# Group loop: the second payload copy moves from the vector engine to the scalar engine, and the row-destination column moves next to the scatter positions

A Trainium2 kernel in raw Bass, reviewed for correctness before it was run.

## The reference

~~~python
import numpy as np
import jax
import jax.numpy as jnp
def _softmax(x, axis=-1):
    return jax.nn.softmax(x, axis=axis)
def _gelu(x):
    return jax.nn.gelu(x, approximate=True)
def _silu(x):
    return jax.nn.silu(x)
def _sigmoid(x):
    return jax.nn.sigmoid(x)
def _layernorm(x, axis=-1, eps=1e-05):
    m = jnp.mean(x, axis=axis, keepdims=True)
    v = jnp.var(x, axis=axis, keepdims=True)
    return (x - m) / jnp.sqrt(v + eps)
def _scatter_add(tgt, idx, src, axis=0):
    return tgt.at[idx].add(src)
def _segment_sum(src, seg, n):
    return jax.ops.segment_sum(src, seg, n)
kernel_name = 'mk_adj_ffn_d1_adj_r2_bff4db'
def setup_inputs(seed: int=0):
    np.random.seed(seed)
    _w = jnp.asarray
    def _rec_inputs():
        import jax
        import jax.numpy as jnp
        _gk = jax.random.key(seed)
        x = -0.0002928 + 1 * jax.random.normal(jax.random.fold_in(_gk, 1), (64, 128, 128), jnp.float32)
        _w = (1.0 + jnp.arange(128, dtype=jnp.float32)) ** (-0.5)
        _w = _w / _w.mean()
        _pij = jnp.clip(0.03125 * _w[:, None] * _w[None, :], 0.0, 1.0)
        _a = jax.random.uniform(jax.random.fold_in(_gk, 2), (64, 128, 128)) < _pij
        adj = _a.astype(jnp.int32)
        return (x, adj)
    x, adj = _rec_inputs()
    def _L0_gnn_setup():
        import jax, jax.numpy as jnp
        import numpy as np
        ALPHA = 0.2
        NEG_BIG = -9000000000000000.0
        key = jax.random.key(seed)
        k1, k2, k3, k4 = jax.random.split(key, 4)
        B, N, Fin, Fout = (8, 1024, 128, 128)
        h = jax.random.normal(k1, (B, N, Fin), dtype=jnp.float32)
        adj = jax.random.randint(k2, (B, N, N), 0, 2, dtype=jnp.int32)
        gain = 1.414
        limW = gain * np.sqrt(6.0 / (Fin + Fout))
        W = jax.random.uniform(k3, (Fin, Fout), dtype=jnp.float32, minval=-limW, maxval=limW)
        lima = gain * np.sqrt(6.0 / (2 * Fout + 1))
        a = jax.random.uniform(k4, (2 * Fout, 1), dtype=jnp.float32, minval=-lima, maxval=lima)
        return {'h': h, 'adj': adj, 'W': W, 'a': a}
    _L0_gnn_all = _L0_gnn_setup()
    _L0_gnn_in = {k: v for k, v in _L0_gnn_all.items() if k in ('W', 'a')}
    del _L0_gnn_all
    def _L0_ffn_setup():
        import jax, jax.numpy as jnp
        import numpy as np
        D_MODEL = 128
        N_EXPERTS = 16
        HIDDEN = 256
        SCALE = 0.02
        key = jax.random.key(seed)
        ks = jax.random.split(key, 5)
        x = jax.random.normal(ks[0], (4, 4096, D_MODEL), dtype=jnp.float32)
        gate_w = jax.random.normal(ks[1], (D_MODEL, N_EXPERTS), dtype=jnp.float32) * SCALE
        gate_b = jnp.zeros((N_EXPERTS,), dtype=jnp.float32)
        w1 = jax.random.normal(ks[2], (N_EXPERTS, D_MODEL, HIDDEN), dtype=jnp.float32) * SCALE
        w2 = jax.random.normal(ks[3], (N_EXPERTS, D_MODEL, HIDDEN), dtype=jnp.float32) * SCALE
        w3 = jax.random.normal(ks[4], (N_EXPERTS, HIDDEN, D_MODEL), dtype=jnp.float32) * SCALE
        return {'x': x, 'gate_w': gate_w, 'gate_b': gate_b, 'w1': w1, 'w2': w2, 'w3': w3}
    _L0_ffn_all = _L0_ffn_setup()
    _L0_ffn_in = {k: v for k, v in _L0_ffn_all.items() if k in ('gate_w', 'gate_b', 'w1', 'w2', 'w3')}
    del _L0_ffn_all
    return {'x': x, 'adj': adj, 'L0_gnn_W': _L0_gnn_in['W'], 'L0_gnn_a': _L0_gnn_in['a'], 'L0_ffn_gate_w': _L0_ffn_in['gate_w'], 'L0_ffn_gate_b': _L0_ffn_in['gate_b'], 'L0_ffn_w1': _L0_ffn_in['w1'], 'L0_ffn_w2': _L0_ffn_in['w2'], 'L0_ffn_w3': _L0_ffn_in['w3']}
def reference(x, adj, L0_gnn_W, L0_gnn_a, L0_ffn_gate_w, L0_ffn_gate_b, L0_ffn_w1, L0_ffn_w2, L0_ffn_w3):
    import jax
    import jax.numpy as jnp
    def _L0_gnn_ref(h, adj, W, a):
        import jax, jax.numpy as jnp
        import numpy as np
        ALPHA = 0.2
        NEG_BIG = -9000000000000000.0
        Wh = jnp.matmul(h, W)
        Fout = W.shape[1]
        a1 = a[:Fout, 0]
        a2 = a[Fout:, 0]
        s1 = jnp.einsum('bnf,f->bn', Wh, a1)
        s2 = jnp.einsum('bnf,f->bn', Wh, a2)
        e = jax.nn.leaky_relu(s1[:, :, None] + s2[:, None, :], negative_slope=ALPHA)
        masked = jnp.where(adj > 0, e, jnp.full_like(e, NEG_BIG))
        attention = jax.nn.softmax(masked, axis=2)
        h_prime = jnp.matmul(attention, Wh)
        return jax.nn.elu(h_prime)
    def _L0_ffn_ref(x, gate_w, gate_b, w1, w2, w3):
        import jax, jax.numpy as jnp
        import numpy as np
        D_MODEL = 128
        N_EXPERTS = 16
        HIDDEN = 256
        SCALE = 0.02
        n_experts = w1.shape[0]
        logits = jnp.einsum('bsd,de->bse', x, gate_w) + gate_b
        probs = jax.nn.softmax(logits, axis=-1)
        top_probs, top_idx = jax.lax.top_k(probs, 2)
        top_probs = top_probs / jnp.sum(top_probs, axis=-1, keepdims=True)
        dispatch = jnp.sum(jax.nn.one_hot(top_idx, n_experts, dtype=x.dtype) * top_probs[..., None], axis=-2)
        h1 = jnp.einsum('bsd,edh->bseh', x, w1)
        h2 = jnp.einsum('bsd,edh->bseh', x, w2)
        hidden = jax.nn.silu(h1) * h2
        expert_out = jnp.einsum('bseh,eho->bseo', hidden, w3)
        return jnp.einsum('bseo,bse->bso', expert_out, dispatch)
    x = x + _L0_gnn_ref(_layernorm(x, axis=-1), adj, L0_gnn_W, L0_gnn_a)
    x = x + _L0_ffn_ref(_layernorm(x, axis=-1), L0_ffn_gate_w, L0_ffn_gate_b, L0_ffn_w1, L0_ffn_w2, L0_ffn_w3)
    return x
_drawn_inputs = setup_inputs
def setup_inputs(seed=0):
    import zlib
    import numpy as np
    out = dict(_drawn_inputs(seed))
    spreads = {'L0_ffn_gate_b': (0.0, 0.8)}
    factors = {'L0_ffn_gate_w': 8.0, 'L0_ffn_w1': 8.0, 'L0_ffn_w2': 8.0, 'L0_ffn_w3': 8.0}
    for name, (base, spread) in spreads.items():
        noise = np.random.default_rng([zlib.crc32(name.encode()), seed]).standard_normal(out[name].shape)
        drawn = base * np.exp(spread * noise) if base else spread * noise
        out[name] = jnp.asarray(drawn.astype(out[name].dtype))
    for name, factor in factors.items():
        out[name] = (out[name] * factor).astype(out[name].dtype)
    return out
~~~

## The kernel before

This version passed the check below.

Parts that the change does not touch are left out, as marked.

~~~python
from contextlib import ExitStack
import concourse.bass as bass
from concourse import mybir
F32 = mybir.dt.float32
F32R = mybir.dt.float32r
F16 = mybir.dt.float16
BF16 = mybir.dt.bfloat16
I32 = mybir.dt.int32
U32 = mybir.dt.uint32
ALU = mybir.AluOpType
ACT = mybir.ActivationFunctionType
AX_X = mybir.AxisListType.X
P = 128
EPS = 1e-5
ALPHA = 0.2
NEG_BIG = -9000000000000000.0
def gnn_moe_kernel(nc, x, adj, gnn_w, gnn_a, gate_w, gate_b, w1, w2, w3, out):
    B, N, D = x.shape
    E, _, H = w1.shape
    assert N == P and D == P and H == 2 * P and E == 16
    Q = 4
    GROUPS = B // Q
    TOKENS = B * N
    K = 2
    REGION = TOKENS + P
    assert REGION % P == 0
    NOWHERE = K * TOKENS
    ROW = D + 4
    U = 12
    TILES = -(-(K * TOKENS // P + E - 1) // U) * U
    COUNT_BASE = REGION // P
    rows_dram = nc.dram_tensor("dispatched_rows", [E * REGION + P, ROW], F32).ap()
    result_dram = nc.dram_tensor("expert_results", [K * TOKENS, D], F32).ap()
    ctx = ExitStack()
    with ctx:
        def sb(name, shape, dt):
            return ctx.enter_context(nc.sbuf_tensor(name, shape, dt))
        def sem(name):
            return ctx.enter_context(nc.semaphore(name))
        bank = [ctx.enter_context(nc.psum_tensor(f"bank{i}", [P, 512], F32)) for i in range(8)]
# ... lines 41 to 43 left out
        W = 4 * H
# ... lines 45 to 52 left out
        expert_no = sb("expert_no", [P, E], F32)
        dest_all = sb("dest_all", [P, K, B], I32)
        eps_col = sb("eps_col", [P, 1], F32)
        zero_rows = sb("zero_rows", [P, ROW], F32)
# ... lines 57 to 64 left out
        bias_row = sb("bias_row", [1, Q, E], F32)
        adj_s = sb("adj_s", [P, 2, Q * N], I32)
        mask = sb("mask", [P, 2, Q * N], BF16)
        x_stats = sb("x_stats", [P, Q, 6], F32)
# ... lines 69 to 88 left out
        pre = sb("pre", [P, Q * D], F32)
        pay = sb("pay", [P, 2, K, Q, ROW], F32)
        h2T = sb("h2T", [P, Q * N], F32)
        logits = sb("logits", [P, Q, E], F32)
# ... lines 93 to 100 left out
        pos_f = sb("pos_f", [P, K, Q], F32)
        pos = sb("pos", [P, 2, K, Q], I32)
        gate = sb("gate", [P, K, B], F32)
        exp_gap = sb("exp_gap", [P, B], F32)
        gden = sb("gden", [P, B], F32)
        end_f = sb("end_f", [P, E], F32)
        end_i = sb("end_i", [P, E], I32)
        cnt_i = sb("cnt_i", [P, E], I32)
        ntile_i = sb("ntile_i", [P, E], I32)
        ntile_f = sb("ntile_f", [P, E], F32)
        ones_e = sb("ones_e", [P, E], F32)
# ... lines 112 to 117 left out
        tab3 = sb("tab3", [P, 2, U], F32)
        table_e = sb("table_e", [U, P], I32)
        table_r = sb("table_r", [U, P], I32)
        rows = sb("rows", [P, U, ROW], F32)
        xT_hi = sb("xT_hi", [P, 2, P], F32R)
# ... lines 123 to 127 left out
        S = 4
        assert S * K * Q * D == E * 2 * D
        res = w3s[:, :].rearrange("p (s k n) -> p s k n", s=S, k=K)
        X_STARTS = [0, 1, 3]
        X_COUNTS = [1, 2, GROUPS - 3]
# ... lines 133 to 137 left out
        w3_in = sem("w3_in")
        scattered = [[sem(f"scattered{i}_{k}") for k in range(K)] for i in range(2)]
        filled = sem("filled")
        rows_in = [sem(f"rows_in{i}") for i in range(U)]
# ... lines 142 to 170 left out
        x2_done = sem("x2_done")
        pay0_done = sem("pay0_done")
        pay1_done = sem("pay1_done")
        h2T_done = sem("h2T_done")
        h2T_copied = sem("h2T_copied")
# ... lines 176 to 218 left out
        def wait(eng, s, value):
            if not isinstance(value, int) or value > 0:
                eng.wait_ge(s, value)
        def wait_apart(eng, *counts):
            counts = [(s, n if isinstance(n, int) else eng.to_reg(n)) for s, n in counts]
            eng.wait_ge(pool_const, 2)
            for s, n in counts:
                wait(eng, s, n)
        def valid(n, end):
            return not isinstance(n, int) or 0 <= n < end
        def iterations(eng, body):
            for it in range(-2, 4):
# ... lines 231 to 248 left out
        def tile_at(trip, j, ahead):
            trip, j = trip + (j + ahead) // U, (j + ahead) % U
            return trip * U + j, trip, j
        def slot_sent(g, slot):
            return 8 * Q * (g - slot)
        def cols(t, g, n=Q * D):
            return t[:, bass.ds(g * n, n)]
        def fill_up(eng, first, end):
            ends = [eng.alloc_register(f"end{e}") for e in range(first, end)]
            eng.wait_ge(end_done, 1)
            eng.reg_load(ends, end_i[0:1, first:end])
            for reg in ends:
                row = eng.snap(reg, donate=True, min_val=0, max_val=E * REGION - P)
                eng.dma_start(rows_dram[bass.ds(row, P), :], zero_rows[:, :]).then_inc(filled, 16)
        block = ctx.enter_context(nc.Block())
        @block.sync
        def _(sp):
# ... lines 266 to 270 left out
            def load_weights(e, slot):
                wait(sp, w12_lo_done, e - 1)
                for w, column in ((w1, 0), (w2, H)):
                    sp.dma_start(w12[:, slot, column:column + H],
                                 w[bass.ds(e, 1), :, :].rearrange("e d h -> (e d) h")).then_inc(w12_in[slot], 16)
                sp.dma_start(w3s[:, bass.ds(e * (2 * D), 2 * D)].rearrange("p (c d) -> p c d", c=2),
                             w3[bass.ds(e, 1), :, :].rearrange("e (c p) d -> p (e c) d", c=2)).then_inc(w3_in, 16)
            def load_adj(g, slot):
                wait(sp, mask_done, g - 1)
                sp.dma_start(adj_s[:, slot, :].rearrange("p (q m) -> p q m", q=Q),
                             adj_v[:, bass.ds(g * Q, Q), :]).then_inc(adj_in[slot], 16)
            load_x(0)
            sp.dma_start(gw[:, :], gnn_w).then_inc(gnn_in, 16)
# ... lines 284 to 304 left out
            fill_up(sp, 0, E // 2)
            for s in scattered[0] + scattered[1]:
                sp.wait_ge(s, 16 * Q * GROUPS // 2)
            sp.wait_ge(filled, 16 * (E + 1))
            sp.wait_ge(table_done, 1)
            def load_rows(trip, j):
                first = sp.value_load(table_r[j:j + 1, bass.ds(trip, 1)], min_val=0, max_val=E * REGION)
                wait(sp, y_out[j], trip * 16)
                sp.dma_start(rows[:, j, :], rows_dram[bass.ds(first, P), :]).then_inc(rows_in[j], 16)
            for j in range(U):
                load_rows(0, j)
# ... lines 316 to 321 left out
            def load_res(g, s):
                wait(sp, sum_done, g - S + 1)
                for k in range(K):
                    sp.dma_start(res[:, s, k, :].rearrange("p (q d) -> p q d", q=Q),
                                 res_v[:, k, bass.ds(g * Q, Q), :]).then_inc(res_in[s], 16)
            for s in range(S):
                load_res(s, s)
# ... lines 329 to 333 left out
        def _(pool):
# ... lines 335 to 344 left out
            nc.gpsimd.iota(tile_no[:, :], [[1, U]], base=0, channel_multiplier=U,
                           allow_small_or_imprecise_dtypes=True)
            nc.gpsimd.iota(dest_all[:, :, :], [[TOKENS, K], [N, B]], base=0, channel_multiplier=1)
            nc.gpsimd.iota(count[:, :], [[COUNT_BASE, E]], base=0, channel_multiplier=0,
                           allow_small_or_imprecise_dtypes=True).then_inc(pool_const, 1)
            def scatter(g, slot):
                wait_apart(pool, (pos_done, g + 1),
                           (pay1_done, g + 1))
                for k in range(K):
                    for q in range(Q):
                        nc.gpsimd.indirect_dma_start(
                            out=rows_dram, out_offset=bass.IndirectOffsetOnAxis(
                                ap=pos[:, slot, k, q:q + 1].bitcast(U32), axis=0),
                            in_=pay[:, slot, k, q, :], in_offset=None,
                        ).then_inc(scattered[slot][k], 16)
            with pool.Fori(0, GROUPS // 2) as pair:
                scatter(pair * 2, 0)
                scatter(pair * 2 + 1, 1)
            def send_y(trip, j):
                wait_apart(pool, (y_copied, trip * U + (j + 1)))
                nc.gpsimd.indirect_dma_start(
                    out=result_dram, out_offset=bass.IndirectOffsetOnAxis(
                        ap=rows[:, j, D:D + 1].bitcast(U32), axis=0),
                    in_=y[:, j, :], in_offset=None, bounds_check=NOWHERE - 1, oob_is_err=False,
# ... lines 369 to 378 left out
        def _(pe):
# ... lines 380 to 388 left out
            def body(it, s):
# ... lines 390 to 406 left out
                if valid(g, GROUPS):
                    pe.wait_ge(pay0_done, g + 1)
                    wait(pe, h2T_copied, g)
                    for q in range(Q):
                        last = nc.tensor.transpose(h2T_ps[:, q * N:(q + 1) * N], pay[:, 1 - s, 0, q, 0:D], ident[:, :])
                    last.then_inc(h2T_done, 1)
                g = it
# ... lines 414 to 434 left out
                if valid(g, GROUPS):
                    if isinstance(g, int) and g == 0:
                        pe.wait_ge(gate_in, 16 * (1 + Q))
                    pe.wait_ge(h2T_copied, g + 1)
# ... lines 439 to 478 left out
            def load_expert(trip, j):
                pe.reg_load(expert_reg[j], table_e[j:j + 1, bass.ds(trip, 1)])
            def read_expert(j):
                expert[j] = pe.snap(expert_reg[j], min_val=0, max_val=E - 1)
            load_expert(0, 0)
            def tile(trip, j):
# ... lines 485 to 489 left out
                if valid(n, TILES):
                    if j < 3:
                        read_expert(m)
                    w = w3s[:, bass.ds(expert[m] * (2 * D), 2 * D)]
                    pe.wait_ge(hidT_copied, n + 1)
                    wait(pe, y_copied, n - 1)
                    for c in range(2):
                        last = nc.tensor.matmul(y_ps[m % 2][:, 0:D], hidT[:, m % 2, c * P:(c + 1) * P],
                                                w[:, c * D:(c + 1) * D], start=(c == 0), stop=(c == 1))
                    last.then_inc(y_done, 1)
                n, tr, m = tile_at(trip, j, -1)
                if valid(n, TILES):
                    pe.wait_ge(hid_done, n + 1)
                    for c in range(2):
                        last = nc.tensor.transpose(gT_ps[m % 2][:, c * P:(c + 1) * P],
                                                   hid[:, m % 2, c * P:(c + 1) * P], ident[:, :])
                    last.then_inc(hidT_done, 1)
                n, tr, m = tile_at(trip, j, 1)
                if valid(n, TILES):
                    read_expert(m)
                    w = w12_split[:, bass.ds(expert[m] * W, W)]
                    pe.wait_ge(xT_lo_done, n + 1)
                    for k, (rows_part, w_part) in enumerate(((xT_hi, 0), (xT_lo, 0), (xT_hi, 2 * H))):
                        last = nc.tensor.matmul(mlp_ps[m % 2][:, :], rows_part[:, m % 2, :], w[:, w_part:w_part + 2 * H],
                                                start=(k == 0), stop=(k == 2))
                    last.then_inc(mlp_done, 1)
                n, tr, m = tile_at(trip, j, 2)
                if valid(n, TILES) and not (isinstance(n, int) and n == 0):
                    load_expert(tr, m)
            tiles(pe, tile)
        @block.scalar
        def _(act):
            nc.scalar.preload_act_table_set("natural_log_exp_and_others")
            act.wait_ge(gwT_done, 1)
            nc.scalar.activation(gwT[:, :], hT_ps[:, 0:P], ACT.Copy).then_inc(gwT_copied, 1)
            act.wait_ge(wa_done, 1)
            nc.scalar.activation(wa_rep[:, :, :], z_ps[:, 0:2 * P], ACT.Copy).then_inc(wa_copied, 1)
            def body(it, s):
                g = it
                if valid(g, GROUPS):
                    act.wait_ge(hT_done, g + 1)
                    wait(act, wh_done, g)
                    nc.scalar.activation(hT[:, :], hT_ps[:, :], ACT.Copy).then_inc(hT_copied, 1)
                g = it - 1
                if valid(g, GROUPS):
                    act.wait_ge(e_done, g + 1)
                    wait(act, pT_done, g)
                    for q in range(Q):
                        last = nc.scalar.activation(prob[:, q * N:(q + 1) * N], neg_e[:, q * N:(q + 1) * N], ACT.Exp,
                                                    bias=neg_max[:, 1 - s, q:q + 1], scale=-1.0,
                                                    accum_out=row_sum[:, 1 - s, q:q + 1])
                    last.then_inc(prob_done, 1)
                g = it - 2
                if valid(g, GROUPS):
                    act.wait_ge(v_done, g + 1)
                    wait(act, x2_done, g)
                    nc.scalar.activation(exp_v[:, :], v1m[:, :], ACT.Exp, bias=ones_e[:, 0:1]).then_inc(exp_done, 1)
                g = it - 3
                if valid(g, GROUPS):
                    act.wait_ge(h2T_done, g + 1)
                    wait(act, logit_done, g)
                    nc.scalar.activation(h2T[:, :], h2T_ps[:, :], ACT.Copy).then_inc(h2T_copied, 1)
                g = it + 1
                if valid(g, GROUPS):
                    wait_apart(act, (rstd_done, g + 1),
                               (hT_done, g))
                    for q in range(Q):
                        last = nc.scalar.activation(h[:, q * D:(q + 1) * D], x_all[:, bass.ds(g * (Q * D) + q * D, D)],
                                                    ACT.Identity, bias=shift[:, Q + q:Q + q + 1],
                                                    scale=rstd[:, Q + q:Q + q + 1])
                    last.then_inc(h_done, 1)
                g = it - 1
                if valid(g, GROUPS):
                    act.wait_ge(pT_done, g + 1)
                    wait(act, o_done, g)
                    nc.scalar.activation(probT[:, :], pT_ps[:, :], ACT.Copy).then_inc(pT_copied, 1)
                g = it
                if valid(g, GROUPS):
                    act.wait_ge(z_done, g + 1)
                    wait(act, e_done, g)
                    nc.scalar.activation(relu_z[:, :], z_ps[:, :], ACT.Relu, scale=1 / ALPHA - 1).then_inc(relu_done, 1)
                if valid(it + 2, GROUPS) or valid(it - 2, GROUPS):
                    act.wait_ge(stats_done, it + 3)
                    nc.scalar.activation(lnv[:, :], mv[:, :, 1], ACT.Ln, bias=eps_col[:, 0:1]).then_inc(ln_done, 1)
                    act.wait_ge(ln_done, it + 3)
                    nc.scalar.activation(rs0[:, :], lnv[:, :], ACT.Exp, scale=-0.5).then_inc(rs_done, 1)
                e = it - 1
                if valid(e, E):
                    wait_apart(act, (w12_in[1 - s], (e - (1 - s)) * 16 + 32))
                    nc.scalar.activation(w12_split[:, bass.ds(e * W, 2 * H)], w12[:, 1 - s, :], ACT.Copy).then_inc(w12_hi_done, 1)
                g = it
                if valid(g, GROUPS):
                    act.wait_ge(wh_done, g + 1)
                    wait(act, o_done, g - 1)
                    nc.scalar.activation(wh[:, s, :], wh_ps[:, :], ACT.Copy, bias=-1.0).then_inc(wh_copied, 1)
                g = it - 2
                if valid(g, GROUPS):
                    counts = [(rstd_done, g + 5)]
                    if not isinstance(g, int) or g >= 2:
                        counts += [(scattered[s][0], slot_sent(g, s))]
                    wait_apart(act, *counts)
                    for q in range(Q):
                        last = nc.scalar.activation(pay[:, s, 0, q, 0:D], x_all[:, bass.ds(g * (Q * D) + q * D, D)],
                                                    ACT.Identity, bias=shift[:, q:q + 1], scale=rstd[:, q:q + 1])
                    last.then_inc(pay0_done, 1)
            iterations(act, body)
            act.wait_ge(gap_done, GROUPS)
            nc.scalar.activation(exp_gap[:, :], gap[:, :], ACT.Exp).then_inc(gap_exp, 1)
            fill_up(act, E // 2, E)
            nc.scalar.preload_act_table_set("silu_and_others")
            def tile(trip, j):
                n, tr, m = tile_at(trip, j, 0)
                if valid(n, TILES):
                    act.wait_ge(mlp_done, n + 1)
                    wait(act, hid_done, n - 1)
                    nc.scalar.activation(silu[:, m % 2, :], mlp_ps[m % 2][:, 0:H], ACT.Silu).then_inc(silu_done, 1)
                n, tr, m = tile_at(trip, j, 2)
                if valid(n, TILES):
                    act.wait_ge(xT_done, n + 1)
                    wait(act, mlp_done, n - 1)
                    nc.scalar.activation(xT_hi[:, m % 2, :], xT_ps[m % 2][:, 0:P], ACT.Copy).then_inc(xT_hi_done, 1)
                n, tr, m = tile_at(trip, j, -2)
                if valid(n, TILES):
                    act.wait_ge(y_done, n + 1)
                    wait(act, y_out[m], tr * 16)
                    nc.scalar.activation(y[:, m, :], y_ps[m % 2][:, 0:D], ACT.Copy).then_inc(y_copied, 1)
            tiles(act, tile)
            out_v = out.rearrange("b n f -> n b f")
            with act.Fori(0, GROUPS) as g:
                act.wait_ge(sum_done, g + 1)
                act.dma_start(out_v[:, bass.ds(g * Q, Q), :],
                              cols(x_all, g).rearrange("p (q f) -> p q f", q=Q)).then_inc(out_done, 16)
        @block.vector
        def _(dve):
            nc.vector.memset(eps_col[:, :], EPS)
            nc.vector.memset(ones_row[:, :], 1.0)
            nc.vector.memset(ones_e[:, :], 1.0)
            nc.vector.memset(mv[:, :, :], 1.0)
            nc.vector.memset(pay[:, :, :, :, D + 1:ROW], 0.0)
            nc.vector.memset(zero_rows[:, 0:D], 0.0)
            nc.vector.memset(zero_rows[:, D:ROW].bitcast(I32), NOWHERE).then_inc(dve_const, 1)
            dve.wait_ge(pool_const, 2)
            nc.vector.tensor_copy(ident_b[:, :], ident[:, :])
            nc.vector.tensor_scalar(region_no[:, :], expert_no[:, :], float(REGION), None, ALU.mult)
            dve.wait_ge(gnn_in, 32)
            for k in range(2):
                last = nc.vector.tensor_copy(a_rep[:, k, :], a_col[:, k:k + 1].to_broadcast([P, P]))
            last.then_inc(a_spread, 1)
            def body(it, s):
                newton = valid(it + 2, GROUPS) or valid(it - 2, GROUPS)
                n = it + 2
                if valid(n, GROUPS):
                    for part, start in enumerate(X_STARTS):
                        if isinstance(n, int) and n == start:
                            dve.wait_ge(x_in[part], 16 * X_COUNTS[part])
                    wait_apart(dve, (stats_done, n))
                    for q in range(Q):
                        last = nc.vector.bn_stats(x_stats[:, q, :], x_all[:, bass.ds(n * (Q * D) + q * D, D)])
                    last.then_inc(x_stats_done, 1)
                g = it - 2
                if valid(g, GROUPS):
                    xg = cols(x_all, g)
                    dve.wait_ge(prob_done, g + 1)
                    nc.vector.reciprocal(inv_sum[:, :], row_sum[:, s, :]).then_inc(inv_done, 1)
                    dve.wait_ge(o_done, g + 1)
                    dve.wait_ge(inv_done, g + 1)
                    wait(dve, exp_done, g)
                    nc.vector.tensor_tensor(v1m[:, :].rearrange("p (q d) -> p q d", q=Q),
                                            o_ps[:, :].rearrange("p (q d) -> p q d", q=Q),
                                            inv_sum[:, :].unsqueeze(2).to_broadcast([P, Q, D]),
                                            ALU.mult).then_inc(v_done, 1)
                m = it + 1
                if valid(m, GROUPS):
                    dve.wait_ge(adj_in[1 - s], (m - (1 - s)) * 8 + 16)
                    wait(dve, z_done, m - 1)
                    nc.vector.tensor_scalar(mask[:, 1 - s, :], adj_s[:, 1 - s, :], 0, NEG_BIG, ALU.is_le, ALU.mult)\
                        .then_inc(mask_done, 1)
                if valid(g, GROUPS):
                    dve.wait_ge(v_done, g + 1)
                    nc.vector.scalar_tensor_tensor(pre[:, :], v1m[:, :], -1.0, xg, ALU.max, ALU.add).then_inc(pre_done, 1)
                g = it - 3
                if valid(g, GROUPS):
                    counts = [(pay0_done, g + 1)]
                    if not isinstance(g, int) or g >= 2:
                        counts += [(scattered[1 - s][1], slot_sent(g, 1 - s))]
                    wait_apart(dve, *counts)
                    nc.vector.tensor_copy(pay[:, 1 - s, 1, :, 0:D], pay[:, 1 - s, 0, :, 0:D])
                    nc.vector.tensor_copy(pay[:, 1 - s, :, :, D].bitcast(I32), dest_all[:, :, bass.ds(g * Q, Q)])\
                        .then_inc(pay1_done, 1)
                g = it - 2
                if valid(g, GROUPS):
                    dve.wait_ge(exp_done, g + 1)
                    dve.wait_ge(pre_done, g + 1)
                    nc.vector.scalar_tensor_tensor(xg, exp_v[:, :], 1.0, pre[:, :], ALU.min, ALU.add)\
                        .then_inc(x2_done, 1)
                if valid(g, GROUPS):
                    wait_apart(dve, (x2_done, g + 1))
                    for q in range(Q):
                        last = nc.vector.bn_stats(x2_stats[:, q, :], x_all[:, bass.ds(g * (Q * D) + q * D, D)])
                    last.then_inc(x2_stats_done, 1)
                if valid(n, GROUPS):
                    wait_apart(dve, (x_stats_done, n + 1),
                               (rstd_done, n))
                    for q in range(Q):
                        last = nc.vector.bn_aggr(mv[:, Q + q, :], x_stats[:, q, :])
                    if not valid(g, GROUPS):
                        last.then_inc(stats_done, 1)
                if valid(g, GROUPS):
                    wait_apart(dve, (x2_stats_done, g + 1),
                               (rstd_done, it + 2))
                    for q in range(Q):
                        last = nc.vector.bn_aggr(mv[:, q, :], x2_stats[:, q, :])
                    last.then_inc(stats_done, 1)
                g = it - 3
                if valid(g, GROUPS):
                    dve.wait_ge(logit_done, g + 1)
                    nc.vector.tensor_copy(logits[:, :, :], logit_ps[:, 0:Q * E]).then_inc(logit_copied, 1)
                    wait_apart(dve, (logit_copied, g + 1))
                    for q in range(Q):
                        last = nc.vector.max(top[:, q, :], logits[:, q, :])
                    last.then_inc(top_done, 1)
                    wait_apart(dve, (top_done, g + 1))
                    for q in range(Q):
                        last = nc.vector.max_index(top_i[:, q, :], top[:, q, :], logits[:, q, :])
                    last.then_inc(top_i_done, 1)
                if newton:
                    dve.wait_ge(rs_done, it + 3)
                    nc.vector.scalar_tensor_tensor(rs1[:, :], mv[:, :, 1], EPS, rs0[:, :], ALU.add, ALU.mult)\
                        .then_inc(rs1_done, 1)
                if valid(g, GROUPS):
                    dve.wait_ge(top_i_done, g + 1)
                    nc.vector.tensor_tensor(
                        chosen[:, :, :, :],
                        expert_no[:, :].unsqueeze(1).unsqueeze(1).to_broadcast([P, K, Q, E]),
                        top_i[:, :, 0:K].rearrange("p q k -> p k q").unsqueeze(3).to_broadcast([P, K, Q, E]),
                        ALU.is_equal).then_inc(each_chosen, 1)
                if newton:
                    dve.wait_ge(rs1_done, it + 3)
                    nc.vector.scalar_tensor_tensor(rs2[:, :], rs1[:, :], -0.5, rs0[:, :], ALU.mult, ALU.mult)\
                        .then_inc(rs2_done, 1)
                if valid(g, GROUPS):
                    nc.vector.tensor_tensor(gap[:, bass.ds(g * Q, Q)], top[:, :, 1], top[:, :, 0], ALU.subtract)\
                        .then_inc(gap_done, 1)
                if newton:
                    dve.wait_ge(rs2_done, it + 3)
                    wait(dve, pay0_done, it - 2)
                    if valid(it + 1, GROUPS):
                        wait(dve, h_done, it + 2)
                    nc.vector.scalar_tensor_tensor(rstd[:, :], rs2[:, :], 1.5, rs0[:, :], ALU.add, ALU.mult)\
                        .then_inc(r_done, 1)
                if valid(g, GROUPS):
                    dve.wait_ge(each_chosen, g + 1)
                    wait(dve, rank_done, g)
                    nc.vector.tensor_tensor(chosen_h[:, :, :], chosen[:, 0, :, :], chosen[:, 1, :, :], ALU.add)\
                        .then_inc(chosen_done, 1)
                if newton:
                    dve.wait_ge(r_done, it + 3)
                    nc.vector.scalar_tensor_tensor(shift[:, :], mv[:, :, 0], -1.0, rstd[:, :], ALU.mult, ALU.mult)\
                        .then_inc(rstd_done, 1)
                if valid(g, GROUPS):
                    dve.wait_ge(chosen_done, g + 1)
                    nc.vector.tensor_reduce(group_n[:, :], chosen_h[:, :, :].rearrange("p q e -> p e q"),
                                            AX_X, ALU.add).then_inc(group_n_done, 1)
                g = it
                if valid(g, GROUPS):
                    wait_apart(dve, (relu_done, g + 1),
                               (prob_done, g))
                    for q in range(Q):
                        last = nc.vector.tensor_tensor_reduce(
                            neg_e[:, q * N:(q + 1) * N], z_ps[:, q * N:(q + 1) * N], relu_z[:, q * N:(q + 1) * N],
                            -ALPHA, 3.0e38, ALU.add, ALU.min, neg_max[:, s, q:q + 1])
                    last.then_inc(e_done, 1)
                e = it - 1
                if valid(e, E):
                    wait_apart(dve, (w12_hi_done, e + 1))
                    nc.vector.tensor_tensor(w12_split[:, bass.ds(e * W + 2 * H, 2 * H)], w12[:, 1 - s, :],
                                            w12_split[:, bass.ds(e * W, 2 * H)].bitcast(F32),
                                            ALU.subtract).then_inc(w12_lo_done, 1)
                g = it - 3
                if valid(g, GROUPS):
                    dve.wait_ge(rank_done, g + 1)
                    nc.vector.tensor_tensor(
                        rank_of[:, :, :, :],
                        rank_ps[:, 0:Q * E].rearrange("p (q e) -> p q e", q=Q).unsqueeze(1).to_broadcast([P, K, Q, E]),
                        chosen[:, :, :, :], ALU.mult).then_inc(rank_of_done, 1)
                    dve.wait_ge(group_n_done, g + 1)
                    nc.vector.tensor_tensor(count[:, :], count[:, :], group_n[:, :], ALU.add).then_inc(count_done, 1)
                    dve.wait_ge(rank_of_done, g + 1)
                    nc.vector.tensor_reduce(pos_f[:, :, :], rank_of[:, :, :, :], AX_X, ALU.add).then_inc(pos_f_done, 1)
                    dve.wait_ge(pos_f_done, g + 1)
                    nc.vector.tensor_copy(pos[:, 1 - s, :, :], pos_f[:, :, :]).then_inc(pos_done, 1)
            iterations(dve, body)
            dve.wait_ge(total_done, 1)
            nc.vector.tensor_copy(end_i[:, :], rank_ps[:, 0:E]).then_inc(end_done, 1)
            nc.vector.scalar_tensor_tensor(cnt_i[:, :], rank_ps[:, 0:E], float(P - 1), region_no[:, :],
                                           ALU.add, ALU.subtract).then_inc(tab_step, 1)
            dve.wait_ge(tab_step, 1)
            nc.vector.tensor_scalar(ntile_i[:, :], cnt_i[:, :], 7, None, ALU.arith_shift_right).then_inc(tab_step, 1)
            dve.wait_ge(tab_step, 2)
            nc.vector.tensor_copy(ntile_f[:, :], ntile_i[:, :]).then_inc(tab_step, 1)
            dve.wait_ge(tab_step, 3)
            nc.vector.tensor_tensor_scan(last_tile[:, :], ones_e[:, :], ntile_f[:, :], 0.0, ALU.mult, ALU.add)
            nc.vector.tensor_scalar(skip[:, :], ntile_f[:, :], -float(P), float(REGION), ALU.mult, ALU.add)\
                .then_inc(tab_step, 1)
            dve.wait_ge(tab_step, 4)
            nc.vector.tensor_tensor(passed[:, :, :], tile_no[:, :].unsqueeze(2).to_broadcast([P, U, E]),
                                    last_tile[:, :].unsqueeze(1).to_broadcast([P, U, E]), ALU.is_ge)\
                .then_inc(tab_step, 1)
            dve.wait_ge(tab_step, 5)
            nc.vector.tensor_tensor(passed_skip[:, :, :], passed[:, :, :],
                                    skip[:, :].unsqueeze(1).to_broadcast([P, U, E]), ALU.mult)
            nc.vector.tensor_reduce(tab[:, 0, :], passed[:, :, :], AX_X, ALU.add).then_inc(tab_step, 1)
            dve.wait_ge(tab_step, 6)
            nc.vector.tensor_reduce(tab[:, 1, :], passed_skip[:, :, :], AX_X, ALU.add)
            nc.vector.tensor_scalar(tab3[:, 0, :], tab[:, 0, :], float(E - 1), None, ALU.min).then_inc(tab_step, 1)
            dve.wait_ge(tab_step, 7)
            nc.vector.scalar_tensor_tensor(tab2[:, 1, :], tile_no[:, :], float(P), tab[:, 1, :], ALU.mult, ALU.add)\
                .then_inc(tab_step, 1)
            dve.wait_ge(tab_step, 8)
            nc.vector.tensor_scalar(tab3[:, 1, :], tab2[:, 1, :], float(E * REGION), None, ALU.min).then_inc(tab_done, 1)
            dve.wait_ge(tabT_done, 1)
            nc.vector.tensor_copy(table_e[:, :], logit_ps[0:U, 0:P])
            nc.vector.tensor_copy(table_r[:, :], logit_ps[0:U, P:2 * P]).then_inc(table_done, 1)
            dve.wait_ge(gap_exp, 1)
            nc.vector.tensor_scalar(gden[:, :], exp_gap[:, :], 1.0, None, ALU.add).then_inc(gate_step, 1)
            dve.wait_ge(gate_step, 1)
            nc.vector.reciprocal(gate[:, 0, :], gden[:, :]).then_inc(gate_step, 1)
            dve.wait_ge(gate_step, 2)
            nc.vector.tensor_tensor(gate[:, 1, :], exp_gap[:, :], gate[:, 0, :], ALU.mult).then_inc(gate_step, 1)
            def tile(trip, j):
                n, tr, m = tile_at(trip, j, 0)
                if valid(n, TILES):
                    dve.wait_ge(silu_done, n + 1)
                    wait(dve, hidT_done, n - 1)
                    nc.vector.tensor_tensor(hid[:, m % 2, :], silu[:, m % 2, :], mlp_ps[m % 2][:, H:2 * H], ALU.mult)\
                        .then_inc(hid_done, 1)
                n, tr, m = tile_at(trip, j, -1)
                if valid(n, TILES):
                    dve.wait_ge(hidT_done, n + 1)
                    wait(dve, y_done, n - 1)
                    nc.vector.tensor_copy(hidT[:, m % 2, :], gT_ps[m % 2][:, 0:H]).then_inc(hidT_copied, 1)
                n, tr, m = tile_at(trip, j, 2)
                if valid(n, TILES):
                    dve.wait_ge(xT_hi_done, n + 1)
                    nc.vector.tensor_tensor(xT_lo[:, m % 2, :], xT_ps[m % 2][:, 0:P], xT_hi[:, m % 2, :].bitcast(F32),
# ... lines 835 to 837 left out
            def gate_results(trip, s):
                g = trip * S + s
                dve.wait_ge(res_in[s], trip * 32 + 32)
                r = res[:, s, :, :].rearrange("p k (q d) -> p k q d", q=Q)
                nc.vector.tensor_tensor(r, r, gate[:, :, bass.ds(g * Q, Q)].unsqueeze(3).to_broadcast([P, K, Q, D]),
                                        ALU.mult).then_inc(gated_done, 1)
            def add_results(g, s):
# ... lines 845 to 855 left out
_INS = ["x", "adj", "L0_gnn_W", "L0_gnn_a", "L0_ffn_gate_w", "L0_ffn_gate_b", "L0_ffn_w1", "L0_ffn_w2", "L0_ffn_w3"]
def kernel(**inputs):
# ... lines 858 to 862 left out
    for name in _INS:
        a = np.ascontiguousarray(inputs[name])
        arrays[f"in_{name}"] = a
        args.append(nc.dram_tensor(f"in_{name}", a.shape, mybir.dt.from_np(a.dtype), kind="ExternalInput").ap())
    x = arrays["in_x"]
    args.append(nc.dram_tensor("out", x.shape, mybir.dt.from_np(x.dtype), kind="ExternalOutput").ap())
# ... lines 869 to 872 left out
~~~

## The change

Each group's normalised rows are staged twice in `pay`, once per chosen expert, before Pool scatters them to DRAM. The change takes the wide copy from `pay[.., 0, ..]` to `pay[.., 1, ..]` off the busy vector engine and issues it on the scalar engine right after the `h2T` evacuation. The small integer column of destinations stays on the vector engine. It is now written just before `pos`, so that `pos_done` announces both.

~~~diff
--- before.py
+++ after.py
@@ -548,8 +548,15 @@
                 if valid(g, GROUPS):
                     act.wait_ge(h2T_done, g + 1)
                     wait(act, logit_done, g)
                     nc.scalar.activation(h2T[:, :], h2T_ps[:, :], ACT.Copy).then_inc(h2T_copied, 1)
+                g = it - 3
+                if valid(g, GROUPS):
+                    counts = [(pay0_done, g + 1)]
+                    if not isinstance(g, int) or g >= 2:
+                        counts += [(scattered[1 - s][1], slot_sent(g, 1 - s))]
+                    wait_apart(act, *counts)
+                    nc.scalar.activation(pay[:, 1 - s, 1, :, 0:D], pay[:, 1 - s, 0, :, 0:D], ACT.Copy).then_inc(pay1_done, 1)
                 g = it + 1
                 if valid(g, GROUPS):
                     wait_apart(act, (rstd_done, g + 1),
                                (hT_done, g))
@@ -666,17 +673,8 @@
                         .then_inc(mask_done, 1)
                 if valid(g, GROUPS):
                     dve.wait_ge(v_done, g + 1)
                     nc.vector.scalar_tensor_tensor(pre[:, :], v1m[:, :], -1.0, xg, ALU.max, ALU.add).then_inc(pre_done, 1)
-                g = it - 3
-                if valid(g, GROUPS):
-                    counts = [(pay0_done, g + 1)]
-                    if not isinstance(g, int) or g >= 2:
-                        counts += [(scattered[1 - s][1], slot_sent(g, 1 - s))]
-                    wait_apart(dve, *counts)
-                    nc.vector.tensor_copy(pay[:, 1 - s, 1, :, 0:D], pay[:, 1 - s, 0, :, 0:D])
-                    nc.vector.tensor_copy(pay[:, 1 - s, :, :, D].bitcast(I32), dest_all[:, :, bass.ds(g * Q, Q)])\
-                        .then_inc(pay1_done, 1)
                 g = it - 2
                 if valid(g, GROUPS):
                     dve.wait_ge(exp_done, g + 1)
                     dve.wait_ge(pre_done, g + 1)
@@ -776,8 +774,10 @@
                     nc.vector.tensor_tensor(count[:, :], count[:, :], group_n[:, :], ALU.add).then_inc(count_done, 1)
                     dve.wait_ge(rank_of_done, g + 1)
                     nc.vector.tensor_reduce(pos_f[:, :, :], rank_of[:, :, :, :], AX_X, ALU.add).then_inc(pos_f_done, 1)
                     dve.wait_ge(pos_f_done, g + 1)
+                    wait_apart(dve, (pay1_done, g + 1))
+                    nc.vector.tensor_copy(pay[:, 1 - s, :, :, D].bitcast(I32), dest_all[:, :, bass.ds(g * Q, Q)])
                     nc.vector.tensor_copy(pos[:, 1 - s, :, :], pos_f[:, :, :]).then_inc(pos_done, 1)
             iterations(dve, body)
             dve.wait_ge(total_done, 1)
             nc.vector.tensor_copy(end_i[:, :], rank_ps[:, 0:E]).then_inc(end_done, 1)
~~~

## The check

The check is the build for the chip, then a run in the instruction-level simulator with its race detector on. The run must end, and the outputs must be finite and agree with the reference within bounds. The ways it can end:

A. it passes
B. a data race: two accesses to the same memory (SBUF, PSUM or DRAM) that nothing orders, a PSUM bank conflict among them
C. a semaphore race: a wait that different increments can meet, or an increment or clear that is not ordered with a wait and can change what the wait sees
D. deadlock or hang: instructions wait on each other for ever, whether the build finds the cycle, the simulator stops, or the run times out
E. NaN or inf turns up in an output or on the way
F. wrong values: finite, but they differ from the reference by more than the check allows
G. a read of memory that was never written or still holds another tile's data, or an access out of bounds
H. the build refuses the kernel: no space, an operand or instruction that the hardware rules do not allow, or a check of the builder such as low-precision accumulation
I. the chip stops the program with an error

## The review, before the run

**`pay[.., 1, .., 0:D]`, new writer ACT.**
- The source is ACT's own `pay0` output from the end of the previous trip. At trip `it`, `pay0` handles group `it-2` in slot `s`. One trip later the copy handles `it-3` in slot `1-s`, the same group and slot.
- The same-engine read after write is guarded by `(pay0_done, g + 1)`. After trip `it-1` that count is `it-2`, which equals `g+1`.
- The previous reader is the scatter of group `g-2`. Each group adds 4 x 16 = 64 to `scattered[slot][1]`, and `slot_sent` is 32 x (g - slot). For g=2 in slot 0 it asks for 64, and for g=3 in slot 1 it also asks for 64. At g=1 inside the loop it asks for 0.
- Group g's own scatter cannot raise that count early, because it waits for `pay1_done >= g + 1`.

**Column D, still DVE.**
- It is written for both k, so both scatters of group `g-2` must be finished.
- DVE no longer waits on `scattered` directly. It waits `(pay1_done, g + 1)`.
- ACT raised that count after waiting for `scattered[1-s][1]`. ACT had also waited for `scattered[..][0]` before `pay0` in the previous trip. Both orders carry over.

**Column D towards Pool.** This is the place that deserves the least trust.
- The column copy has no increment of its own, and `pay1_done` no longer covers it.
- Pool also waits `(pos_done, g + 1)`, which the next DVE instruction raises. DVE retires in order, and the earlier version relied on the same thing: its wide copy had no increment and the column copy after it signalled. The `last_tile` scan followed by `skip` works the same way.
- The padding columns D+1 onward were memset at the start by DVE and are also covered by `pos_done`.

**`pos` reuse.** DVE overwrites `pos[:, 1 - s]` after the `pay1_done` wait, so group `g-2`'s scatters have finished reading their offsets. The `pos_f_done` wait before the copy is kept.

**`pay[.., 0, ..]` reuse.** ACT writes it again two trips later. PE's transpose is covered by ACT's `h2T_done` wait. The scatter is covered by `scattered[s][0]`. The copy's read is on ACT itself and precedes that scatter. DVE's column D is disjoint from PE's `0:D`.

**Other orders the removed DVE wait might have carried.**
- `rstd` and `shift` keep `wait(dve, pay0_done, it - 2)` and the `h_done` wait.
- `mv` is guarded by `rstd_done`, which follows `rs_done` and hence ACT's `Ln`.
- `row_sum`, `neg_max`, `v1m` and `exp_v` have their own waits (`e_done`, `prob_done`, `exp_done`, `x2_done`).
- No PSUM access moved, and the new ACT copy is SBUF to SBUF.

**Deadlock.**
- DVE's late wait needs ACT's early part of the same trip. Up to there ACT needs PE results, `e_done` of the previous trip and `v_done`, which DVE raises early in this trip.
- DVE has already waited for `relu_done` of this trip, which ACT issues after the new copy. The new wait is therefore normally met on arrival.
- ACT's scatter wait concerns group `it-5`, whose `pos_done` comes from DVE trip `it-2`. There is no cycle.

**Counts.** `pay1_done` rises once per valid group, 16 in all, from one engine. Pool asks for 1 to 16 and DVE asks for the same. The epilogue uses the same `valid(g, GROUPS)` on both engines, so the last group is covered at trip 18. SP's final scatter total is unchanged at 512 per semaphore.

**Operands and numerics.** Source and destination are both fp32 `[P, 4, 128]` with row stride 132. `ACT.Copy` leaves the integer column out, so no integer bits pass through float arithmetic. The Trainium skill's "ScalarE: Activation LUTs" page lists copy among the cheap functions present in every table set, so no table switch is at stake. ACT needs two more wait registers per half trip, still fewer `wait_apart` registers than DVE uses.

Chances: A 92%, B 3%, C 1%, D 1%, E 0.5%, F 1%, G 0.5%, H 1%, I 0%.

Forecast: A.

## The result

The version passed the check.

## An earlier try

An earlier version of this change failed with a data race:

~~~text
RaceCondition: Single-core race (core 0)
WRITE(pay) without proper synchronization with prior op READ(pay) that updates scattered1_1 to 400, but this WRITE only waited on scattered1_1 >= 384. The prior op is SDMA packets on SWDGE queue 0 (qPoolDynamic) engines 0,1,2,3,4,5,6,7,8,9,10,11,12,13,14,15 (#108 on engine 0).
Prior Instruction I-784 :  PL DMACopy out=[dt.float32@dispatched_rows_set:[[132, 133248], [1, 132]]] in=[dt.float32@pay_set+1584:[[2112, 128], [1, 132]], dt.uint32@pos_set+12:[[16, 128], [1, 1]], R[Pool_last_index_782]] queue=qPoolDynamic mode=Copy oob_is_err=True cce_op=AluOpType.bypass single_packet=False ant_dge_precooked=False  update:S[scattered1_1]+=16
Current Instruction I-4885 : DVE TensorCopy wait:S[pos_f_done]>=16 out=[dt.int32@pay_set+1184:[[2112, 128], [132, 8]]] in=[dt.int32@dest_all_set+60:[[128, 128], [64, 2], [1, 4]]] 
~~~

From that version to this one:

~~~diff
--- before.py
+++ after.py
@@ -769,18 +769,19 @@
                     nc.vector.tensor_tensor(
                         rank_of[:, :, :, :],
                         rank_ps[:, 0:Q * E].rearrange("p (q e) -> p q e", q=Q).unsqueeze(1).to_broadcast([P, K, Q, E]),
                         chosen[:, :, :, :], ALU.mult).then_inc(rank_of_done, 1)
                     dve.wait_ge(group_n_done, g + 1)
                     nc.vector.tensor_tensor(count[:, :], count[:, :], group_n[:, :], ALU.add).then_inc(count_done, 1)
                     dve.wait_ge(rank_of_done, g + 1)
                     nc.vector.tensor_reduce(pos_f[:, :, :], rank_of[:, :, :, :], AX_X, ALU.add).then_inc(pos_f_done, 1)
                     dve.wait_ge(pos_f_done, g + 1)
+                    wait_apart(dve, (pay1_done, g + 1))
                     nc.vector.tensor_copy(pay[:, 1 - s, :, :, D].bitcast(I32), dest_all[:, :, bass.ds(g * Q, Q)])
                     nc.vector.tensor_copy(pos[:, 1 - s, :, :], pos_f[:, :, :]).then_inc(pos_done, 1)
             iterations(dve, body)
             dve.wait_ge(total_done, 1)
             nc.vector.tensor_copy(end_i[:, :], rank_ps[:, 0:E]).then_inc(end_done, 1)
             nc.vector.scalar_tensor_tensor(cnt_i[:, :], rank_ps[:, 0:E], float(P - 1), region_no[:, :],
                                            ALU.add, ALU.subtract).then_inc(tab_step, 1)
             dve.wait_ge(tab_step, 1)
             nc.vector.tensor_scalar(ntile_i[:, :], cnt_i[:, :], 7, None, ALU.arith_shift_right).then_inc(tab_step, 1)
~~~

## Which parts matter

Each of these was run through the same check:

- the change without its part at lines 552 to 552 (from `g = it + 1`) of the kernel before: deadlocked ("DeadlockException: Deadlock detected! / simulate(): machine quiescent with 7 timeline(s) still parked — deadlock: /   core 0 I-1101: parked on SemWait { wait: SyncWait { sync_type: semaphore, id: 174, ant_name: Some("h2T_copied"), wait_mode: sem_ge_reg, wait_value: None, wait_reg: Some("PE_tmp_1070") }, receive_overhead_ns: 12 }")
- the change without its part at lines 670 to 678 (from `g = it - 3`) of the kernel before: failed with a data race ("RaceCondition: Single-core race (core 0) / WRITE(pay) without proper synchronization with prior op WRITE(pay) which is DVE instruction #122, but this WRITE is only synchronized with DVE instructions through #119. / Prior Instruction I-4151 : DVE TensorCopy wait:S[pay0_done]>=1 out=[dt.float32@pay_set+528:[[2112, 128], [132, 4], [1, 128]]] in=[dt.float32@pay_set:[[2112, 128], [132, 4], [1, 128]]] ")
- the change without its part at lines 780 to 780 (from `nc.vector.tensor_copy(pos[:, 1 - s, :, :], pos_f[:, :, :]).then_inc(po`) of the kernel before: read memory that it had not written, or went out of bounds ("RuntimeError: Attempt to read data for sbuf tensor pay (id: 52) accessed memory that's partially uninitialized")

## Why

**Column D against the scatters of group g-2.** This is the place the earlier try decides. DVE no longer waits on `scattered`. It gets that order from ACT, through `wait_apart(dve, (pay1_done, g + 1))`, because ACT raises `pay1_done` only after its own wait on `scattered[1 - s][1]`.

The try without that line raced, and its numbers name the spot. The write reads `dest_all` from offset 60, so g = 60 / 4 = 15 and the trip is `it` = 18. The write lands at `pay` + 1184 = 1056 + 128, which is column D of slot 1. The prior read is at 1584 = 1056 + 528, which is slot 1, k = 1, q = 0. It takes `scattered1_1` from 384 to 400, so it is the first k = 1 transfer of group 13. Group 15 needs `slot_sent(15, 1)` = 32 x 14 = 448. DVE had only 384, which is `slot_sent(13, 1)`.

By the printed code, earlier trips are covered without the line.
- Up to trip 15, DVE waits on `relu_done` of the same trip, which ACT issues after the payload copy.
- In trips 16 and 17 the `rs_done` wait does the same.
- In trip 18, `it`, `it + 2`, `it - 2` and `it - 1` are all outside their ranges. The remaining links from ACT to DVE come from before the copy: `h2T_copied`, through PE to `logit_done`, precedes it in ACT's order. The new wait is the missing edge there.

DVE never waits on `scattered` itself in that try, so the 384 had to reach it through another engine. That shows that the detector follows order passed along by other engines.

**The k = 0 half of column D.** ACT waited on `scattered[s][0]` before writing `pay0` one trip earlier, and the `pay1_done` edge carries this too. No run isolates it.

**Column D towards Pool.** The column copy has no increment. The `pos` copy after it on DVE raises `pos_done`, and Pool waits on that. The passing run shows that the check accepts this order. The run without the added column lines read uninitialised bytes of `pay`: the start-up memset covers only `D + 1:ROW`, and ACT's copy covers only `0:D`.

**One writer of the wide copy.** With the old DVE block kept, two writers of `pay[.., 1, ..]` existed. The detector named DVE's copy to `pay` + 528 (slot 0, k = 1, after `pay0_done` >= 1) as the unordered earlier write. The other instruction is not printed. By the code it is ACT's copy, which has no wait on DVE's.

**Liveness.** In code order, DVE's wait stands near the end of its trip. ACT's copy stands early in the same trip, after the `h2T` evacuation. ACT's needs before it include PE results such as `h2T_done`, `e_done` of the previous trip, `v_done`, which DVE raises early in the trip, and the scatters of group `it - 5`. In the printed code none depends on DVE passing its new wait in this trip, and the passing run met no deadlock.

Without the ACT block, no printed line raises `pay1_done`. DVE then stops in trip 3 for group 0. ACT stops in the next trip at `v_done`, before its `h2T` copy, so `h2T_copied` stays short. That agrees with the one parked wait that is printed, PE's on `h2T_copied`. The other six are not printed.

**Not settled.** Not run: dropping the `scattered` or `pay0_done` count from ACT's copy, or swapping the column copy and the `pos` copy. Whether the change saves time is not shown.

## On a chip

The column copy's arrival in `pay` is announced only by the increment on the next DVE instruction, before a DMA reads it. The Trainium skill's "VectorE: DVE Perf Modes" page says that the flush between DVE operations is not a data-visibility fence, but its measurements concern same-engine reads and do not cover this case. A simulator pass therefore leaves it open, although by the code the earlier kernel already signalled an unmarked DVE copy through the next one.

## The review in hindsight

The forecast was right. The deciding step was the second block: it saw that DVE had lost its direct `scattered` wait and that the change closes the gap with `(pay1_done, g + 1)`, which ACT raises only after its own `scattered` waits. The earlier try shows that exactly this edge is needed.

There is one real flaw. Under deadlock the review says "DVE has already waited for `relu_done` of this trip" and calls the new wait "normally met on arrival". The `relu_done` wait exists only while `valid(it, GROUPS)` is true, up to trip 15; in trips 16 and 17 the `rs_done` wait does the same work. In trip 18 there is no `relu_done` and no `rs_done` wait, and in the printed code the new wait is the only thing that orders the write after the k = 1 scatters of group 13. The conclusion did not suffer, since the wait is there. Taken one step further, though, the remark would have made the line look redundant, and the earlier try shows the cost.

The place given least trust, column D towards Pool, passed the check. The riskier spot was the same column against the older scatters, in the last trip.

## What to carry to other kernels

When a write moves to another engine, list every wait that went with it, and check that the accesses left behind still inherit each one. Check the drain trips of a software pipeline separately: an order that other stages supply by accident in the steady state can vanish in the last trip, as the earlier try did for group 15. Also check that each column of a shared buffer still has a writer, that two writers of one column are ordered, and that the moved semaphore still has its increment. The three runs with a part left out failed on just these: two unordered writers, a column with none, and a wait that nothing met.
